# A change to a kernel

A Trainium2 kernel in Tile for eight cores. Each change is traced through the code before it is run; then its result is given, and at the end why.

## The inputs

From the reference program:

~~~python
kernel_name = 'mk_adaln_d1_jaxref_r8_e23f24'
_drawn_inputs = setup_float32
def setup_float32(seed: int=0):
    np.random.seed(seed)
    _w = jnp.asarray
    def _L0_attn_setup():
        import jax, jax.numpy as jnp
        import numpy as np
        HIDDEN = 128
        B, S = (8, 256)
        key = jax.random.key(0)
        k_in, k_w, k_b = jax.random.split(key, 3)
        inputs = jax.random.normal(k_in, (B, S, HIDDEN), dtype=jnp.float32)
        Wq = jax.random.normal(k_w, (HIDDEN, HIDDEN), dtype=jnp.float32) / np.sqrt(HIDDEN)
        bq = jax.random.normal(k_b, (HIDDEN,), dtype=jnp.float32) * 0.01
        return {'inputs': inputs, 'Wq': Wq, 'bq': bq}
    _L0_attn_in = _L0_attn_setup()
    def _L0_ffn_setup():
        import jax, jax.numpy as jnp
        import numpy as np
        B, S, H, FFN, E = (2, 256, 128, 512, 8)
        key = jax.random.key(0)
        k0, k1, k2, k3 = jax.random.split(key, 4)
        return {'hidden_states': jax.random.normal(k0, (B, S, H), dtype=jnp.float32), 'Wr': jax.random.normal(k1, (H, E), dtype=jnp.float32) * 0.02, 'br': jnp.zeros((E,), dtype=jnp.float32), 'W1': jax.random.normal(k2, (E, H, FFN), dtype=jnp.float32) * 0.02, 'W2': jax.random.normal(k3, (E, FFN, H), dtype=jnp.float32) * 0.02}
    _L0_ffn_in = _L0_ffn_setup()
    _L0_c = _w((lambda *s: np.random.randn(*s).astype(np.float32) * 0.05)(16, 128))
    _L0_wmod = _w((lambda *s: np.random.randn(*s).astype(np.float32) * 0.05)(128, 6 * 128) * 128 ** (-0.5))
    _d = {'L0_attn_inputs': _L0_attn_in['inputs'], 'L0_attn_Wq': _L0_attn_in['Wq'], 'L0_attn_bq': _L0_attn_in['bq'], 'L0_ffn_Wr': _L0_ffn_in['Wr'], 'L0_ffn_br': _L0_ffn_in['br'], 'L0_ffn_W1': _L0_ffn_in['W1'], 'L0_ffn_W2': _L0_ffn_in['W2'], 'L0_c': _L0_c, 'L0_wmod': _L0_wmod}
    _x0 = _d['L0_attn_inputs']
    _d['L0_attn_inputs'] = jax.random.normal(jax.random.fold_in(jax.random.key(0), 1), (16, 512, 128), dtype=_x0.dtype)
    del _x0
    return _d
def setup_float32(seed=0):
    import zlib
    import numpy as np
    out = dict(_drawn_inputs(seed))
    spreads = {'L0_ffn_br': (0.0, 0.8)}
    factors = {'L0_attn_bq': 8.0, 'L0_ffn_Wr': 8.0, 'L0_ffn_W1': 7.475, 'L0_ffn_W2': 7.415}
    for name, (base, spread) in spreads.items():
        noise = np.random.default_rng([zlib.crc32(name.encode()), seed]).standard_normal(out[name].shape)
        drawn = base * np.exp(spread * noise) if base else spread * noise
        out[name] = jnp.asarray(drawn.astype(out[name].dtype))
    for name, factor in factors.items():
        out[name] = (out[name] * factor).astype(out[name].dtype)
    return out
def setup_inputs():
    return {k: jnp.asarray(v).astype(jnp.bfloat16) for k, v in setup_float32(0).items()}
~~~

## The kernel

This version passes the check below.

~~~python
from concourse import mybir, bass
from concourse.bass import RemoteDMATransfer, Dst
from concourse.libnrt import get_dma_mask_from_physical, logical_to_physical_core_id, PhysicalAddress
from concourse.masks import make_identity
BF=mybir.dt.bfloat16; F32=mybir.dt.float32; F16=mybir.dt.float16; I32=mybir.dt.int32
A=mybir.ActivationFunctionType; ALU=mybir.AluOpType; AX=mybir.AxisListType
ET=mybir.EngineType
NW = 15
NS = NW * 64
def input_shard_spec():
    return {"L0_attn_inputs": (("core_a", "core_b", "hbm"), None, None), "L0_c": (("core_a", "core_b", "hbm"), None)}
def kernel(tc, ins, outs):
    nc = tc.nc
    V, S, T, G = nc.vector, nc.scalar, nc.tensor, nc.gpsimd
    x, c, wmod = ins["L0_attn_inputs"], ins["L0_c"], ins["L0_wmod"]
    Wq, bq, Wr, br = ins["L0_attn_Wq"], ins["L0_attn_bq"], ins["L0_ffn_Wr"], ins["L0_ffn_br"]
    W1, W2 = ins["L0_ffn_W1"], ins["L0_ffn_W2"]
    with tc.sbuf_pool(name="const", bufs=1) as cp, tc.sbuf_pool(name="work", bufs=2) as wp, \
            tc.psum_pool(name="pbig", bufs=3) as pb, tc.psum_pool(name="psm", bufs=2) as ps:
        xa = cp.tile([128, 2, 4, 128], BF, name="xa")
        nc.sync.dma_start(out=xa[:], in_=x[:, :, :].flatten().rearrange("(b p j h) -> p b j h", b=2, p=128, h=128))
        rows = cp.tile([3, 128], BF, name="rows")
        nc.scalar.dma_start(out=rows[0:2, :], in_=c[:, :])
        nc.scalar.dma_start(out=rows[2:3, :], in_=bq[:].rearrange("(a h) -> a h", a=1))
        wm = cp.tile([128, 768], BF, name="wm")
        nc.scalar.dma_start(out=wm[:], in_=wmod[:, :])
        wq = cp.tile([128, 128], BF, name="wq")
        nc.sync.dma_start(out=wq[:], in_=Wq[:, :])
        wr = cp.tile([128, 8], BF, name="wr")
        nc.sync.dma_start(out=wr[:], in_=Wr[:, :])
        brt = cp.tile([1, 8], BF, name="brt")
        nc.sync.dma_start(out=brt[:], in_=br[:].rearrange("(a h) -> a h", a=1))
        w1 = cp.tile([128, 8, 512], BF, name="w1")
        nc.sync.dma_start(out=w1[:], in_=W1[:, :, :].rearrange("e h f -> h e f"))
        w2 = cp.tile([128, 8, 512], BF, name="w2")
        nc.sync.dma_start(out=w2[:], in_=W2[:, :, :].rearrange("e (p c) h -> p e (c h)", p=128))
        idf = cp.tile([128, 128], F32, name="idf")
        make_identity(nc, idf[:])
        idb = cp.tile([128, 128], BF, name="idb")
        V.tensor_copy(idb[:], idf[:])
        id16 = cp.tile([128, 128], F16, name="id16")
        V.tensor_copy(id16[:], idf[:])
        onesf = cp.tile([128, 128], F32, name="onesf")
        V.memset(onesf[:], 1.0)
        onesb = cp.tile([128, 128], BF, name="onesb")
        V.memset(onesb[:], 1.0)
        ub = cp.tile([128, 128], BF, name="ub")
        G.affine_select(out=ub[:], in_=onesb[:], pattern=[[1, 128]], compare_op=ALU.is_gt, fill=0.0, base=0, channel_multiplier=-1)
        iof = cp.tile([128, NS], F16, name="iof")
        G.iota(iof[:], pattern=[[1, NS]], base=0, channel_multiplier=0, allow_small_or_imprecise_dtypes=True)
        slc = cp.tile([128, 8], F32, name="slc")
        G.iota(slc[:], pattern=[[128, 8]], base=0, channel_multiplier=1, allow_small_or_imprecise_dtypes=True)
        eo = cp.tile([128, 8], F32, name="eo")
        G.iota(eo[:], pattern=[[64, 8]], base=0, channel_multiplier=0, allow_small_or_imprecise_dtypes=True)
        eo2 = cp.tile([128, 8], F32, name="eo2")
        G.iota(eo2[:], pattern=[[-64, 8]], base=448, channel_multiplier=0, allow_small_or_imprecise_dtypes=True)
        mi = cp.tile([1, 7, 8], F32, name="mi")
        G.iota(mi[:], pattern=[[1, 7], [0, 8]], base=0, channel_multiplier=0, allow_small_or_imprecise_dtypes=True)
        rst = cp.tile([128, 4, 8], F32, name="rst")
        V.memset(rst[:], 1.0)
        V.memset(rst[:, :, 0:1], 0.0)
        ptr = ps.tile([128, 512], BF, name="sm")
        T.transpose(ptr[:, 0:3], rows[:], idb[0:3, 0:3])
        T.transpose(ptr[:, 128:256], wq[:], idb[:])
        cT = cp.tile([128, 4], F32, name="cT")
        V.tensor_copy(cT[:, 0:3], ptr[:, 0:3])
        wqT = cp.tile([128, 128], F32, name="wqT")
        S.copy(wqT[:], ptr[:, 128:256])
        bqc = cT[:, 2:3]
        th = cp.tile([128, 2], F32, name="th")
        S.activation(th[:], cT[:, 0:2], A.Tanh, scale=0.5)
        V.tensor_scalar(out=th[:], in0=th[:], scalar1=0.5, scalar2=0.5, op0=ALU.mult, op1=ALU.add)
        V.tensor_tensor(out=th[:], in0=th[:], in1=cT[:, 0:2], op=ALU.mult)
        sil = cp.tile([128, 4], BF, name="sil")
        V.tensor_copy(sil[:, 0:2], th[:])
        V.tensor_tensor(out=sil[:, 2:4], in0=th[:], in1=sil[:, 0:2], op=ALU.subtract)
        pm = ps.tile([128, 512], F32, name="sm")
        for i in (0, 1, 2, 5, 4, 3):
            T.matmul(pm[:, i * 4:i * 4 + 4], wm[:, i * 128:(i + 1) * 128], sil[:], start=True, stop=True)
        mod = cp.tile([128, 6, 2], F32, name="mod")
        modl = cp.tile([128, 6, 4], F32, name="modl")
        V.tensor_copy(modl[:].rearrange("p a b -> p (a b)"), pm[:, 0:24])
        V.tensor_tensor(out=mod[:], in0=modl[:, :, 0:2], in1=modl[:, :, 2:4], op=ALU.add)
        V.tensor_scalar(out=mod[:, 1:5:3, :], in0=mod[:, 1:5:3, :], scalar1=1.0, scalar2=None, op0=ALU.add)
        sg = cp.tile([128, 2, 2], F32, name="sg")
        gg = cp.tile([128, 2, 2], F32, name="gg")
        gs = mod[:, 2:6:3, :]
        V.tensor_scalar(out=sg[:], in0=gs, scalar1=0.0, scalar2=2.0, op0=ALU.is_ge, op1=ALU.mult)
        V.tensor_scalar(out=gg[:], in0=gs, scalar1=-1.0, scalar2=0.25, op0=ALU.mult, op1=ALU.max)
        V.tensor_tensor(out=gg[:], in0=gs, in1=gg[:], op=ALU.max)
        V.scalar_tensor_tensor(out=gs, in0=sg[:], scalar=-1.0, in1=gg[:], op0=ALU.add, op1=ALU.mult)
        M = lambda i, b: mod[:, i, b:b + 1]
        MB = lambda i, n: mod[:, i, :].rearrange("p (b o) -> p b o", o=1).to_broadcast([128, 2, n])
        def rsqrt(v, y, n):
            t = wp.tile([128, 8], I32, name="rt")
            V.tensor_single_scalar(out=t[:, 0:n], in_=v.bitcast(I32), scalar=1, op=ALU.logical_shift_right)
            V.tensor_scalar(out=y.bitcast(I32), in0=t[:, 0:n], scalar1=-1, scalar2=0x5f3759df, op0=ALU.mult, op1=ALU.add)
            q = wp.tile([128, 8], F32, name="rq")
            for _ in range(2):
                V.tensor_tensor(out=q[:, 0:n], in0=y, in1=y, op=ALU.mult)
                V.scalar_tensor_tensor(out=q[:, 0:n], in0=q[:, 0:n], scalar=-0.5, in1=v, op0=ALU.mult, op1=ALU.mult)
                V.scalar_tensor_tensor(out=y, in0=q[:, 0:n], scalar=1.5, in1=y, op0=ALU.add, op1=ALU.mult)
        st = cp.tile([128, 8, 6], F32, name="st")
        mv = cp.tile([128, 8, 2], F32, name="mv")
        for k in range(8):
            V.bn_stats(out=st[:, k, :], in_=xa[:, k // 4, k % 4, :])
            V.bn_aggr(out=mv[:, k, :], in_=st[:, k, :])
        v1 = cp.tile([128, 8], F32, name="v1")
        rs1 = cp.tile([128, 8], F32, name="rs1")
        V.tensor_scalar(out=v1[:], in0=mv[:, :, 1], scalar1=1e-5, scalar2=None, op0=ALU.add)
        rsqrt(v1[:], rs1[:], 8)
        n1 = cp.tile([128, 8, 128], BF, name="n1")
        for k in range(8):
            V.tensor_scalar(out=n1[:, k, :], in0=xa[:, k // 4, k % 4, :], scalar1=mv[:, k, 0:1], scalar2=rs1[:, k:k + 1], op0=ALU.subtract, op1=ALU.mult)
        dga = cp.tile([128, 2, 128], BF, name="dga")
        for b in range(2):
            V.tensor_scalar(out=dga[:, b, :], in0=idb[:], scalar1=M(2, b), scalar2=None, op0=ALU.mult)
        R = cp.tile([128, 2, 18], F32, name="R")
        sums = cp.tile([128, 2, 35], F32, name="sums")
        gaw = cp.tile([128, 2, 9], F32, name="gaw")
        V.memset(R[:, :, 8:9], 1.0)
        V.tensor_tensor(out=R[:, :, 0:8], in0=wr[:].rearrange("p (o e) -> p o e", o=1).to_broadcast([128, 2, 8]), in1=MB(4, 8), op=ALU.mult)
        V.tensor_tensor(out=gaw[:], in0=R[:, :, 0:9], in1=MB(2, 9), op=ALU.mult)
        pg = ps.tile([128, 512], F32, name="sm")
        T.matmul(pg[:, 0:18], wqT[:], gaw[:].rearrange("p b e -> p (b e)"), start=True, stop=True)
        gpre = pg[:, 0:18].rearrange("p (b e) -> p b e", b=2)
        V.tensor_tensor(out=R[:, :, 9:18], in0=gpre, in1=MB(1, 9), op=ALU.mult)
        V.tensor_copy(sums[:, :, 0:18], R[:])
        V.tensor_tensor(out=sums[:, :, 18:27], in0=gpre, in1=MB(0, 9), op=ALU.mult)
        V.scalar_tensor_tensor(out=sums[:, :, 18:27], in0=gaw[:], scalar=bqc, in1=sums[:, :, 18:27], op0=ALU.mult, op1=ALU.add)
        V.tensor_tensor(out=sums[:, :, 27:35], in0=wr[:].rearrange("p (o e) -> p o e", o=1).to_broadcast([128, 2, 8]), in1=MB(3, 8), op=ALU.mult)
        V.tensor_tensor(out=sums[0:1, :, 27:35], in0=sums[0:1, :, 27:35], in1=brt[:].rearrange("p (o e) -> p o e", o=1).to_broadcast([1, 2, 8]), op=ALU.add)
        V.tensor_scalar(out=sums[:, :, 0:8], in0=sums[:, :, 0:8], scalar1=-1.0 / 128, scalar2=None, op0=ALU.mult)
        Rh = cp.tile([128, 2, 2, 18], BF, name="Rh")
        V.tensor_copy(Rh[:, 0], R[:])
        V.tensor_tensor(out=Rh[:, 1], in0=R[:], in1=Rh[:, 0], op=ALU.subtract)
        gbb = cp.tile([128, 2], BF, name="gbb")
        V.tensor_copy(gbb[:], mod[:, 5, :])
        T.matmul(pg[:, 64:134], onesf[:], sums[:].rearrange("p b e -> p (b e)"), start=True, stop=True)
        for b in range(2):
            T.matmul(pg[:, 256 + b * 128:384 + b * 128], gbb[:, b:b + 1].to_broadcast([128, 128]), idb[:], start=True, stop=True)
        rb = cp.tile([128, 2, 35], F32, name="rb")
        V.tensor_copy(rb[:].rearrange("p b e -> p (b e)"), pg[:, 64:134])
        gbr = cp.tile([128, 2, 128], F32, name="gbr")
        S.copy(gbr[:].rearrange("p a h -> p (a h)"), pg[:, 256:512])
        RB = lambda b, lo, hi: rb[:, b, lo:hi].rearrange("p (o e) -> p o e", o=1).to_broadcast([128, 4, hi - lo])
        CB = lambda ap, n: ap.rearrange("p (j o) -> p j o", o=1).to_broadcast([128, 4, n])
        mine = cp.tile([128, 2, 512], BF, name="mine")
        gath = cp.tile([128, 2, 8, 512], BF, name="gath")
        scale = 128 ** -0.5
        w1v = w1[:].rearrange("p e (f c) -> p e c f", c=4)
        w2v = w2[:].rearrange("p e (c h) -> p e c h", c=4)
        def batch(b):
            xT = wp.tile([128, 512], BF, name="xT")
            px = ps.tile([128, 512], BF, name="sm")
            for j in range(4):
                T.transpose(px[:, j * 128:(j + 1) * 128], xa[:, b, j, :], idb[:])
            S.copy(xT[:], px[:])
            pt = ps.tile([128, 512], BF, name="sm")
            for j in range(4):
                T.transpose(pt[:, j * 128:(j + 1) * 128], n1[:, b * 4 + j, :], idb[:])
            hT = wp.tile([128, 512], BF, name="hT")
            S.activation(hT[:], pt[:], A.Identity, scale=M(1, b), bias=M(0, b))
            pq = ps.tile([128, 512], F32, name="sm")
            T.matmul(pq[:], wq[:], hT[:], start=True, stop=True)
            QT = wp.tile([128, 512], BF, name="QT")
            S.activation(QT[:], pq[:], A.Identity, bias=bqc)
            sT = [pb.tile([128, 2, 512], F32, name="big") for _ in range(2)]
            mx = wp.tile([128, 4], BF, name="mx")
            for j in range(4):
                T.matmul(sT[j // 2][:, j % 2, :], QT[:, j * 128:(j + 1) * 128], QT[:], start=True, stop=True)
            vx = wp.tile([128, 4, 147], BF, name="vx")
            pv = ps.tile([128, 512], F32, name="sm")
            for j in range(4):
                T.matmul(pv[:, j * 128:(j + 1) * 128], QT[:, j * 128:(j + 1) * 128], dga[:, b, :], start=True, stop=True)
            S.copy(vx[:, :, 0:128], pv[:].rearrange("p (j h) -> p j h", j=4))
            G.memset(vx[:, :, 146:147], 1.0)
            for h in range(2):
                V.tensor_reduce(out=mx[:, h * 2:h * 2 + 2], in_=sT[h][:], op=ALU.max, axis=AX.X, negate=True)
            yield
            pr = ps.tile([128, 512], F32, name="sm")
            prv = pr[:, 0:72].rearrange("p (j e) -> p j e", j=4)
            for j in range(4):
                for k in range(2):
                    T.matmul(prv[:, j, :], xT[:, j * 128:(j + 1) * 128], Rh[:, k, b, :], start=(k == 0), stop=(k == 1))
            Lk = wp.tile([128, 4, 9], F32, name="Lk")
            V.tensor_tensor(out=Lk[:], in0=prv[:, :, 0:9], in1=RB(b, 18, 27), op=ALU.add)
            vw = wp.tile([128, 4, 9], F32, name="vw")
            V.tensor_tensor(out=vw[:], in0=RB(b, 9, 18), in1=CB(mv[:, b * 4:b * 4 + 4, 0], 9), op=ALU.mult)
            V.tensor_tensor(out=vw[:], in0=prv[:, :, 9:18], in1=vw[:], op=ALU.subtract)
            V.tensor_tensor(out=vw[:], in0=vw[:], in1=CB(rs1[:, b * 4:b * 4 + 4], 9), op=ALU.mult)
            V.tensor_copy(vx[:, :, 128:137], vw[:])
            V.tensor_tensor(out=vx[:, :, 137:146], in0=vw[:], in1=vx[:, :, 128:137], op=ALU.subtract)
            for j in range(4):
                for q in range(4):
                    T.matmul(sT[j // 2][:, j % 2, q * 128:(q + 1) * 128], mx[:, q:q + 1].to_broadcast([128, 128]), idb[:], start=False, stop=True, skip_group_check=True)
            PT = wp.tile([128, 4, 512], BF, name="PT")
            for h in range(2):
                S.activation(PT[:, 2 * h:2 * h + 2, :], sT[h][:], A.Exp, scale=scale)
            po = pb.tile([128, 2, 512], F32, name="big")
            pov = po[:].rearrange("p a (c n) -> p (a c) n", c=2)
            for j in range(4):
                for k in range(4):
                    T.matmul(pov[:, j, 0:147], PT[:, k, j * 128:(j + 1) * 128], vx[:, k, :], start=(k == 0), stop=(k == 3))
            yield
            dn = wp.tile([128, 4], F32, name="dn")
            V.reciprocal(out=dn[:], in_=pov[:, :, 146])
            x2 = wp.tile([128, 4, 128], BF, name="x2")
            st2 = wp.tile([128, 4, 6], F32, name="st2")
            mv2 = wp.tile([128, 4, 2], F32, name="mv2")
            for j in range(4):
                V.scalar_tensor_tensor(out=x2[:, j, :], in0=pov[:, j, 0:128], scalar=dn[:, j:j + 1], in1=xa[:, b, j, :], op0=ALU.mult, op1=ALU.add)
                V.bn_stats(out=st2[:, j, :], in_=x2[:, j, :])
                V.bn_aggr(out=mv2[:, j, :], in_=st2[:, j, :])
            lg = wp.tile([128, 4, 9], F32, name="lg")
            ah = wp.tile([128, 4, 9], F32, name="ah")
            V.tensor_copy(ah[:], pov[:, :, 128:137])
            V.tensor_tensor(out=lg[:], in0=ah[:], in1=pov[:, :, 137:146], op=ALU.add)
            V.tensor_tensor(out=lg[:], in0=lg[:], in1=CB(dn[:], 9), op=ALU.mult)
            V.tensor_tensor(out=lg[:], in0=lg[:], in1=Lk[:], op=ALU.add)
            u9 = wp.tile([128, 4, 8], F32, name="u9")
            V.tensor_tensor(out=u9[:], in0=RB(b, 0, 8), in1=lg[:, :, 8:9].to_broadcast([128, 4, 8]), op=ALU.mult)
            l8 = wp.tile([128, 4, 8], F32, name="l8")
            V.tensor_tensor(out=l8[:], in0=lg[:, :, 0:8], in1=u9[:], op=ALU.add)
            v2 = wp.tile([128, 4], F32, name="v2")
            rs2 = wp.tile([128, 4], F32, name="rs2")
            V.tensor_scalar(out=v2[:], in0=mv2[:, :, 1], scalar1=1e-5, scalar2=None, op0=ALU.add)
            rsqrt(v2[:], rs2[:], 4)
            V.tensor_tensor(out=l8[:], in0=l8[:], in1=CB(rs2[:], 8), op=ALU.mult)
            V.tensor_tensor(out=l8[:], in0=l8[:], in1=RB(b, 27, 35), op=ALU.add)
            lm = wp.tile([128, 4], F32, name="lm")
            V.tensor_reduce(out=lm[:], in_=l8[:], op=ALU.max, axis=AX.X)
            eq = wp.tile([128, 4, 8], F32, name="eq")
            inc = wp.tile([128, 4, 8], F32, name="inc")
            mk = wp.tile([128, 4, 8], BF, name="mk")
            fl = lambda t: t[:].rearrange("p j e -> p (j e)")
            V.tensor_tensor(out=eq[:], in0=l8[:], in1=CB(lm[:], 8), op=ALU.is_equal)
            V.tensor_tensor_scan(out=fl(inc), data0=fl(rst), data1=fl(eq), initial=0.0, op0=ALU.mult, op1=ALU.add)
            V.scalar_tensor_tensor(out=mk[:], in0=inc[:], scalar=1.0, in1=eq[:], op0=ALU.is_equal, op1=ALU.mult)
            mp = wp.tile([128, 4], F32, name="mp")
            S.activation(mp[:], lm[:], A.Tanh, scale=0.5)
            yield
            pk = ps.tile([128, 512], F32, name="sm")
            pkv = pk[:, 0:32].rearrange("p (j e) -> p j e", j=4)
            for j in range(4):
                T.matmul(pk[:, 32:40], onesb[:], mk[:, j, :], start=(j == 0), stop=(j == 3))
            T.matmul(pk[:, 0:32], ub[:], fl(mk), start=True, stop=False)
            for j in range(3):
                n = 3 - j
                T.matmul(pkv[:, j + 1:4, :], onesb[:], mk[:, j:j + 1, :].to_broadcast([128, n, 8]), start=False, stop=(j == 2))
            ni = wp.tile([128, 8], I32, name="ni")
            V.tensor_scalar(out=ni[:], in0=pk[:, 32:40], scalar1=63.0, scalar2=None, op0=ALU.add)
            V.tensor_single_scalar(out=ni[:], in_=ni[:], scalar=6, op=ALU.logical_shift_right)
            nov = wp.tile([128, 8], F32, name="nov")
            V.tensor_scalar(out=nov[:], in0=ni[:], scalar1=-1.0, scalar2=0.0, op0=ALU.add, op1=ALU.max)
            oi = wp.tile([128, 8], F32, name="oi")
            V.tensor_tensor_scan(out=oi[:], data0=onesf[:, 0:8], data1=nov[:], initial=0.0, op0=ALU.mult, op1=ALU.add)
            ec = wp.tile([1, 7, 8], F32, name="ec")
            V.tensor_tensor(out=ec[:], in0=oi[0:1, :].rearrange("p (o e) -> p o e", o=1).to_broadcast([1, 7, 8]), in1=mi[:], op=ALU.is_le)
            es = wp.tile([1, 7], F32, name="es")
            V.tensor_reduce(out=es[:], in_=ec[:], op=ALU.add, axis=AX.X)
            ei = wp.tile([1, 7], I32, name="ei")
            V.tensor_scalar(out=ei[:], in0=es[:], scalar1=7.0, scalar2=None, op0=ALU.min)
            _, ev = nc.values_load_multi_w_load_instructions(ei[0:1, 0:7], engines=[ET.SP], min_val=0, max_val=7, skip_runtime_bounds_check_because="clamped on device")
            s1 = wp.tile([128, 7, 512], BF, name="s1")
            s2 = wp.tile([128, 7, 512], BF, name="s2")
            for m in range(7):
                nc.sync.dma_start(out=s1[:, m, :], in_=W1[bass.ds(ev[m], 1), :, :].rearrange("e h f -> h (e f)"))
                nc.sync.dma_start(out=s2[:, m, :], in_=W2[bass.ds(ev[m], 1), :, :].rearrange("e (p c) h -> p (e c h)", p=128))
            cE = wp.tile([128, 8], F32, name="cE")
            V.tensor_tensor(out=cE[:], in0=oi[:], in1=nov[:], op=ALU.subtract)
            V.scalar_tensor_tensor(out=cE[:], in0=cE[:], scalar=64.0, in1=eo2[:], op0=ALU.mult, op1=ALU.add)
            B8 = lambda t: t[:].rearrange("p (o e) -> p o e", o=1).to_broadcast([128, 4, 8])
            dd = wp.tile([128, 4, 8], F32, name="dd")
            V.scalar_tensor_tensor(out=dd[:], in0=pkv, scalar=64.0, in1=B8(cE), op0=ALU.is_ge, op1=ALU.mult)
            V.tensor_tensor(out=dd[:], in0=dd[:], in1=pkv, op=ALU.add)
            V.tensor_tensor(out=dd[:], in0=dd[:], in1=B8(eo), op=ALU.add)
            V.tensor_tensor(out=dd[:], in0=dd[:], in1=mk[:], op=ALU.mult)
            de = wp.tile([128, 4], F32, name="de")
            V.tensor_reduce(out=de[:], in_=dd[:], op=ALU.add, axis=AX.X)
            d16 = wp.tile([128, 4], F16, name="d16")
            V.tensor_copy(d16[:], de[:])
            n2 = wp.tile([128, 4, 128], BF, name="n2")
            pe = wp.tile([128, 4, NS], BF, name="pe")
            for j in range(4):
                V.tensor_scalar(out=n2[:, j, :], in0=x2[:, j, :], scalar1=mv2[:, j, 0:1], scalar2=rs2[:, j:j + 1], op0=ALU.subtract, op1=ALU.mult)
                V.tensor_scalar(out=pe[:, j, :], in0=iof[:], scalar1=de[:, j:j + 1], scalar2=None, op0=ALU.is_equal)
            V.tensor_scalar(out=mp[:], in0=mp[:], scalar1=0.5, scalar2=0.5, op0=ALU.mult, op1=ALU.add)
            pd = ps.tile([128, 512], F32, name="sm")
            for j in range(4):
                T.matmul(pd[:, j * 128:(j + 1) * 128], d16[:, j:j + 1].to_broadcast([128, 128]), id16[:], start=True, stop=True)
            dr = wp.tile([128, 512], F16, name="dr")
            S.copy(dr[:], pd[:])
            pX = pb.tile([128, 2, 512], F32, name="big")
            for h, w in ((0, 512), (1, NS - 512)):
                for j in range(4):
                    T.matmul(pX[:, h, 0:w], n2[:, j, :], pe[:, j, h * 512:h * 512 + w], start=(j == 0), stop=(j == 3))
            xs = wp.tile([128, NS], BF, name="xs")
            S.activation(xs[:, 0:NS], pX[:].rearrange("p a n -> p (a n)")[:, 0:NS], A.Identity, scale=M(4, b), bias=M(3, b))
            q = wp.tile([128, 8, 512], BF, name="q")
            for w in range(8):
                V.tensor_scalar(out=q[:, w, :], in0=dr[:], scalar1=slc[:, w:w + 1], scalar2=None, op0=ALU.is_equal)
            yield
            s1v = s1[:].rearrange("p e (f c) -> p e c f", c=4)
            s2v = s2[:].rearrange("p e (c h) -> p e c h", c=4)
            py = pb.tile([128, 2, 512], F32, name="big")
            for g in range(4):
                p1 = pb.tile([128, 4, 4, 64], F32, name="big")
                nwin = min(4, NW - g * 4)
                for i in range(nwin):
                    w = g * 4 + i
                    for k in range(4):
                        lw = w1v[:, w, k, :] if w < 8 else s1v[:, w - 8, k, :]
                        T.matmul(p1[:, i, k, :], lw, xs[:, w * 64:w * 64 + 64], start=True, stop=True)
                gl = wp.tile([128, 4, 4, 64], BF, name="gl")
                S.activation(gl[:, 0:nwin], p1[:, 0:nwin], A.Gelu)
                for i2 in range(2):
                    blk = g * 2 + i2
                    for k in range(4):
                        for i3 in range(2):
                            i = min(i2 * 2 + i3, nwin - 1)
                            w = g * 4 + i
                            rw = w2v[:, w, k, :] if w < 8 else s2v[:, w - 8, k, :]
                            T.matmul(py[i3 * 64:i3 * 64 + 64, blk // 4, (blk % 4) * 128:(blk % 4) * 128 + 128], gl[:, i, k, :], rw, start=(k == 0), stop=(k == 3))
            Y = wp.tile([128, 8, 128], BF, name="Y")
            for h in range(2):
                V.tensor_tensor(out=Y[:, h * 4:h * 4 + 4, :], in0=py[:, h, :].rearrange("p (j h) -> p j h", j=4), in1=gbr[:, b:b + 1, :].to_broadcast([128, 4, 128]), op=ALU.mult)
            yield
            pf = ps.tile([128, 512], F32, name="sm")
            for j in range(4):
                for w in range(8):
                    T.matmul(pf[:, j * 128:(j + 1) * 128], q[:, w, j * 128:(j + 1) * 128], Y[:, w, :], start=(w == 0), stop=(w == 7))
            for j in range(4):
                V.scalar_tensor_tensor(out=mine[:, b, j * 128:(j + 1) * 128], in0=pf[:, j * 128:(j + 1) * 128], scalar=mp[:, j:j + 1], in1=x2[:, j, :], op0=ALU.mult, op1=ALU.add)
        B = [batch(0), batch(1)]
        for b in (0, 1, 0, 1, 0, 1, 0, 1, 0, 1, 0, 1):
            next(B[b], None)
        ov = outs[0][:].flatten().rearrange("(r b p f) -> p r b f", r=8, b=2, p=128)
        with tc.collective(replica_groups=[list(range(8))], shared_outs=[gath[:]], sems=2) as cc:
            for b in range(2):
                for arm in tc.SwitchCoreId([ET.Pool, ET.SP], n=512):
                    rank = arm.logical % 8
                    base = arm.logical - rank
                    def ph(r): return logical_to_physical_core_id((base + r) % 128, arm.node_id_4, trn_type="TRN2")
                    p0 = ph(0)
                    dpa = PhysicalAddress.from_phys(p0)
                    mask = get_dma_mask_from_physical(arm.pa.phys, p0)
                    cc.remote_dma_fused([RemoteDMATransfer(dma_engine_mask=mask, src=mine[:, b, :], dsts=[Dst(gath[:, b, rank, :], rid=dpa.rid, pnc=dpa.pnc, write_sem=cc.sems[b].sem)])])
                    if rank == 0:
                        tot = sum(bin(get_dma_mask_from_physical(ph(r), p0)).count("1") for r in range(8))
                        cc.wait_inc(cc.sems[b], tot, acquire=[gath[:, b]])
                        nc.sync.dma_start(out=ov[:, :, b, :], in_=gath[:, b])
~~~

## The check

Each version is built for the chip and then run in the instruction-level simulator with its race detector on. The run must end, and the outputs must be finite and agree with the reference within bounds. A version can fail by a data race, a semaphore race, a deadlock, NaN or inf, wrong values, a read of memory that it has not written, or a refusal by the build. The simulator fills memory that was never written with NaN and refuses most reads of bytes that still belong to an earlier tile. Tile gives a tile its slot at its first write; tiles of one tag take their slots in the order in which the code first writes them, while other ready work may be reordered; a deadlock over slots is found when the kernel is built. The race detector takes semaphore waits and drains, with what follows from them, as order. Queue order serves between TensorE's matmuls and transposes, except in the row-tile case below; on another engine it does not order a compute instruction's write after an earlier compute instruction's read, whatever the distance. It also counts as data races, when nothing orders them, two engines on one PSUM bank and 32-partition quadrant, reads included; two matmuls from different row tiles of one tiling mode into one bank and quadrant; and two Pool instructions in which different Q7 cores both read or both write the same 16 partitions, the cores being counted from each operand's start partition. A wait on an engine's compute instruction covers its earlier compute instructions. Most reads of SBUF or PSUM bytes last written under another tensor's name are refused, padding included.

## Change 1, to the kernel above

~~~diff
--- before.py
+++ after.py
@@ -1,7 +1,6 @@
 from concourse import mybir, bass
 from concourse.bass import RemoteDMATransfer, Dst
 from concourse.libnrt import get_dma_mask_from_physical, logical_to_physical_core_id, PhysicalAddress
-from concourse.masks import make_identity
 BF=mybir.dt.bfloat16; F32=mybir.dt.float32; F16=mybir.dt.float16; I32=mybir.dt.int32
 A=mybir.ActivationFunctionType; ALU=mybir.AluOpType; AX=mybir.AxisListType
 ET=mybir.EngineType
@@ -34,18 +33,22 @@
         nc.sync.dma_start(out=w1[:], in_=W1[:, :, :].rearrange("e h f -> h e f"))
         w2 = cp.tile([128, 8, 512], BF, name="w2")
         nc.sync.dma_start(out=w2[:], in_=W2[:, :, :].rearrange("e (p c) h -> p e (c h)", p=128))
-        idf = cp.tile([128, 128], F32, name="idf")
-        make_identity(nc, idf[:])
-        idb = cp.tile([128, 128], BF, name="idb")
-        V.tensor_copy(idb[:], idf[:])
-        id16 = cp.tile([128, 128], F16, name="id16")
-        V.tensor_copy(id16[:], idf[:])
+        onesb = cp.tile([128, 128], BF, name="onesb")
+        V.memset(onesb[:], 1.0)
         onesf = cp.tile([128, 128], F32, name="onesf")
         V.memset(onesf[:], 1.0)
-        onesb = cp.tile([128, 128], BF, name="onesb")
-        V.memset(onesb[:], 1.0)
+        warm = pb.tile([128, 2, 512], F32, name="big")
+        for _ in range(24):
+            T.matmul(warm[:, 0, 0:128], onesb[:], onesb[:], start=True, stop=True)
+        idb = cp.tile([128, 128], BF, name="idb")
+        G.affine_select(out=idb[:], in_=onesb[:], pattern=[[1, 128]], compare_op=ALU.is_equal, fill=0.0, base=0, channel_multiplier=-1)
+        id16 = cp.tile([128, 128], F16, name="id16")
+        G.tensor_copy(id16[:], idb[:])
         ub = cp.tile([128, 128], BF, name="ub")
         G.affine_select(out=ub[:], in_=onesb[:], pattern=[[1, 128]], compare_op=ALU.is_gt, fill=0.0, base=0, channel_multiplier=-1)
+        addc = cp.tile([128, 6, 2], F32, name="addc")
+        V.memset(addc[:], 0.0)
+        V.memset(addc[:, 1:5:3, :], 1.0)
         iof = cp.tile([128, NS], F16, name="iof")
         G.iota(iof[:], pattern=[[1, NS]], base=0, channel_multiplier=0, allow_small_or_imprecise_dtypes=True)
         slc = cp.tile([128, 8], F32, name="slc")
@@ -69,25 +72,23 @@
         bqc = cT[:, 2:3]
         th = cp.tile([128, 2], F32, name="th")
         S.activation(th[:], cT[:, 0:2], A.Tanh, scale=0.5)
-        V.tensor_scalar(out=th[:], in0=th[:], scalar1=0.5, scalar2=0.5, op0=ALU.mult, op1=ALU.add)
-        V.tensor_tensor(out=th[:], in0=th[:], in1=cT[:, 0:2], op=ALU.mult)
         sil = cp.tile([128, 4], BF, name="sil")
-        V.tensor_copy(sil[:, 0:2], th[:])
-        V.tensor_tensor(out=sil[:, 2:4], in0=th[:], in1=sil[:, 0:2], op=ALU.subtract)
+        sf = cp.tile([128, 2], F32, name="sf")
+        V.scalar_tensor_tensor(out=sil[:, 0:2], in0=th[:], scalar=1.0, in1=cT[:, 0:2], op0=ALU.add, op1=ALU.mult)
+        V.scalar_tensor_tensor(out=sf[:], in0=th[:], scalar=1.0, in1=cT[:, 0:2], op0=ALU.add, op1=ALU.mult)
+        V.tensor_tensor(out=sil[:, 2:4], in0=sf[:], in1=sil[:, 0:2], op=ALU.subtract)
         pm = ps.tile([128, 512], F32, name="sm")
         for i in (0, 1, 2, 5, 4, 3):
-            T.matmul(pm[:, i * 4:i * 4 + 4], wm[:, i * 128:(i + 1) * 128], sil[:], start=True, stop=True)
+            for k in range(2):
+                T.matmul(pm[:, i * 2:i * 2 + 2], wm[:, i * 128:(i + 1) * 128], sil[:, k * 2:k * 2 + 2], start=(k == 0), stop=(k == 1))
         mod = cp.tile([128, 6, 2], F32, name="mod")
-        modl = cp.tile([128, 6, 4], F32, name="modl")
-        V.tensor_copy(modl[:].rearrange("p a b -> p (a b)"), pm[:, 0:24])
-        V.tensor_tensor(out=mod[:], in0=modl[:, :, 0:2], in1=modl[:, :, 2:4], op=ALU.add)
-        V.tensor_scalar(out=mod[:, 1:5:3, :], in0=mod[:, 1:5:3, :], scalar1=1.0, scalar2=None, op0=ALU.add)
+        V.scalar_tensor_tensor(out=mod[:], in0=pm[:, 0:12].rearrange("p (a b) -> p a b", b=2), scalar=0.5, in1=addc[:], op0=ALU.mult, op1=ALU.add)
         sg = cp.tile([128, 2, 2], F32, name="sg")
         gg = cp.tile([128, 2, 2], F32, name="gg")
         gs = mod[:, 2:6:3, :]
         V.tensor_scalar(out=sg[:], in0=gs, scalar1=0.0, scalar2=2.0, op0=ALU.is_ge, op1=ALU.mult)
-        V.tensor_scalar(out=gg[:], in0=gs, scalar1=-1.0, scalar2=0.25, op0=ALU.mult, op1=ALU.max)
-        V.tensor_tensor(out=gg[:], in0=gs, in1=gg[:], op=ALU.max)
+        V.scalar_tensor_tensor(out=gg[:], in0=gs, scalar=-1.0, in1=gs, op0=ALU.mult, op1=ALU.max)
+        V.tensor_scalar(out=gg[:], in0=gg[:], scalar1=0.25, scalar2=None, op0=ALU.max)
         V.scalar_tensor_tensor(out=gs, in0=sg[:], scalar=-1.0, in1=gg[:], op0=ALU.add, op1=ALU.mult)
         M = lambda i, b: mod[:, i, b:b + 1]
         MB = lambda i, n: mod[:, i, :].rearrange("p (b o) -> p b o", o=1).to_broadcast([128, 2, n])
@@ -100,49 +101,65 @@
                 V.tensor_tensor(out=q[:, 0:n], in0=y, in1=y, op=ALU.mult)
                 V.scalar_tensor_tensor(out=q[:, 0:n], in0=q[:, 0:n], scalar=-0.5, in1=v, op0=ALU.mult, op1=ALU.mult)
                 V.scalar_tensor_tensor(out=y, in0=q[:, 0:n], scalar=1.5, in1=y, op0=ALU.add, op1=ALU.mult)
-        st = cp.tile([128, 8, 6], F32, name="st")
-        mv = cp.tile([128, 8, 2], F32, name="mv")
-        for k in range(8):
-            V.bn_stats(out=st[:, k, :], in_=xa[:, k // 4, k % 4, :])
-            V.bn_aggr(out=mv[:, k, :], in_=st[:, k, :])
+        nm1 = cp.tile([128, 8], F32, name="nm1")
         v1 = cp.tile([128, 8], F32, name="v1")
         rs1 = cp.tile([128, 8], F32, name="rs1")
-        V.tensor_scalar(out=v1[:], in0=mv[:, :, 1], scalar1=1e-5, scalar2=None, op0=ALU.add)
-        rsqrt(v1[:], rs1[:], 8)
+        nr1 = cp.tile([128, 8], F32, name="nr1")
         n1 = cp.tile([128, 8, 128], BF, name="n1")
-        for k in range(8):
-            V.tensor_scalar(out=n1[:, k, :], in0=xa[:, k // 4, k % 4, :], scalar1=mv[:, k, 0:1], scalar2=rs1[:, k:k + 1], op0=ALU.subtract, op1=ALU.mult)
+        st = cp.tile([128, 4, 6], F32, name="st")
+        mv = cp.tile([128, 4, 2], F32, name="mv")
+        sq = cp.tile([128, 8], F32, name="sq")
+        junk = cp.tile([128, 128], BF, name="junk")
+        for k in range(4):
+            V.bn_stats(out=st[:, k, :], in_=xa[:, 0, k, :])
+        for k in range(4):
+            V.bn_aggr(out=mv[:, k, :], in_=st[:, k, :])
+        V.tensor_scalar(out=v1[:, 0:4], in0=mv[:, :, 1], scalar1=1e-5, scalar2=None, op0=ALU.add)
+        V.tensor_scalar(out=nm1[:, 0:4], in0=mv[:, :, 0], scalar1=-1.0, scalar2=None, op0=ALU.mult)
+        for k in range(4):
+            S.activation(junk[:], xa[:, 1, k, :], A.Identity, accum_out=sq[:, k:k + 1])
+        V.tensor_scalar(out=nm1[:, 4:8], in0=sq[:, 0:4], scalar1=-1.0 / 128, scalar2=None, op0=ALU.mult)
+        for k in range(4):
+            S.activation(junk[:], xa[:, 1, k, :], A.Square, bias=nm1[:, 4 + k:5 + k], accum_out=sq[:, 4 + k:5 + k])
+        V.tensor_scalar(out=v1[:, 4:8], in0=sq[:, 4:8], scalar1=1.0 / 128, scalar2=1e-5, op0=ALU.mult, op1=ALU.add)
+        for b in range(2):
+            sl = slice(b * 4, b * 4 + 4)
+            rsqrt(v1[:, sl], rs1[:, sl], 4)
+            V.tensor_tensor(out=nr1[:, sl], in0=nm1[:, sl], in1=rs1[:, sl], op=ALU.mult)
+            for k in range(b * 4, b * 4 + 4):
+                S.activation(n1[:, k, :], xa[:, b, k % 4, :], A.Identity, scale=rs1[:, k:k + 1], bias=nr1[:, k:k + 1])
         dga = cp.tile([128, 2, 128], BF, name="dga")
-        for b in range(2):
-            V.tensor_scalar(out=dga[:, b, :], in0=idb[:], scalar1=M(2, b), scalar2=None, op0=ALU.mult)
         R = cp.tile([128, 2, 18], F32, name="R")
         sums = cp.tile([128, 2, 35], F32, name="sums")
         gaw = cp.tile([128, 2, 9], F32, name="gaw")
-        V.memset(R[:, :, 8:9], 1.0)
-        V.tensor_tensor(out=R[:, :, 0:8], in0=wr[:].rearrange("p (o e) -> p o e", o=1).to_broadcast([128, 2, 8]), in1=MB(4, 8), op=ALU.mult)
-        V.tensor_tensor(out=gaw[:], in0=R[:, :, 0:9], in1=MB(2, 9), op=ALU.mult)
-        pg = ps.tile([128, 512], F32, name="sm")
-        T.matmul(pg[:, 0:18], wqT[:], gaw[:].rearrange("p b e -> p (b e)"), start=True, stop=True)
-        gpre = pg[:, 0:18].rearrange("p (b e) -> p b e", b=2)
-        V.tensor_tensor(out=R[:, :, 9:18], in0=gpre, in1=MB(1, 9), op=ALU.mult)
-        V.tensor_copy(sums[:, :, 0:18], R[:])
-        V.tensor_tensor(out=sums[:, :, 18:27], in0=gpre, in1=MB(0, 9), op=ALU.mult)
-        V.scalar_tensor_tensor(out=sums[:, :, 18:27], in0=gaw[:], scalar=bqc, in1=sums[:, :, 18:27], op0=ALU.mult, op1=ALU.add)
-        V.tensor_tensor(out=sums[:, :, 27:35], in0=wr[:].rearrange("p (o e) -> p o e", o=1).to_broadcast([128, 2, 8]), in1=MB(3, 8), op=ALU.mult)
-        V.tensor_tensor(out=sums[0:1, :, 27:35], in0=sums[0:1, :, 27:35], in1=brt[:].rearrange("p (o e) -> p o e", o=1).to_broadcast([1, 2, 8]), op=ALU.add)
-        V.tensor_scalar(out=sums[:, :, 0:8], in0=sums[:, :, 0:8], scalar1=-1.0 / 128, scalar2=None, op0=ALU.mult)
         Rh = cp.tile([128, 2, 2, 18], BF, name="Rh")
-        V.tensor_copy(Rh[:, 0], R[:])
-        V.tensor_tensor(out=Rh[:, 1], in0=R[:], in1=Rh[:, 0], op=ALU.subtract)
         gbb = cp.tile([128, 2], BF, name="gbb")
-        V.tensor_copy(gbb[:], mod[:, 5, :])
-        T.matmul(pg[:, 64:134], onesf[:], sums[:].rearrange("p b e -> p (b e)"), start=True, stop=True)
+        rb = cp.tile([128, 2, 35], F32, name="rb")
+        gbr = cp.tile([128, 2, 128], F32, name="gbr")
         for b in range(2):
-            T.matmul(pg[:, 256 + b * 128:384 + b * 128], gbb[:, b:b + 1].to_broadcast([128, 128]), idb[:], start=True, stop=True)
-        rb = cp.tile([128, 2, 35], F32, name="rb")
-        V.tensor_copy(rb[:].rearrange("p b e -> p (b e)"), pg[:, 64:134])
-        gbr = cp.tile([128, 2, 128], F32, name="gbr")
-        S.copy(gbr[:].rearrange("p a h -> p (a h)"), pg[:, 256:512])
+            V.tensor_scalar(out=dga[:, b, :], in0=idb[:], scalar1=M(2, b), scalar2=None, op0=ALU.mult)
+        def router_consts():
+            V.memset(R[:, :, 8:9], 1.0)
+            V.tensor_tensor(out=R[:, :, 0:8], in0=wr[:].rearrange("p (o e) -> p o e", o=1).to_broadcast([128, 2, 8]), in1=MB(4, 8), op=ALU.mult)
+            V.tensor_tensor(out=gaw[:], in0=R[:, :, 0:9], in1=MB(2, 9), op=ALU.mult)
+            pg = ps.tile([128, 512], F32, name="sm")
+            T.matmul(pg[:, 0:18], wqT[:], gaw[:].rearrange("p b e -> p (b e)"), start=True, stop=True)
+            gpre = pg[:, 0:18].rearrange("p (b e) -> p b e", b=2)
+            V.tensor_tensor(out=R[:, :, 9:18], in0=gpre, in1=MB(1, 9), op=ALU.mult)
+            V.tensor_copy(sums[:, :, 0:18], R[:])
+            V.tensor_tensor(out=sums[:, :, 18:27], in0=gpre, in1=MB(0, 9), op=ALU.mult)
+            V.scalar_tensor_tensor(out=sums[:, :, 18:27], in0=gaw[:], scalar=bqc, in1=sums[:, :, 18:27], op0=ALU.mult, op1=ALU.add)
+            V.tensor_tensor(out=sums[:, :, 27:35], in0=wr[:].rearrange("p (o e) -> p o e", o=1).to_broadcast([128, 2, 8]), in1=MB(3, 8), op=ALU.mult)
+            V.tensor_tensor(out=sums[0:1, :, 27:35], in0=sums[0:1, :, 27:35], in1=brt[:].rearrange("p (o e) -> p o e", o=1).to_broadcast([1, 2, 8]), op=ALU.add)
+            V.tensor_scalar(out=sums[:, :, 0:8], in0=sums[:, :, 0:8], scalar1=-1.0 / 128, scalar2=None, op0=ALU.mult)
+            V.tensor_copy(Rh[:, 0], R[:])
+            V.tensor_tensor(out=Rh[:, 1], in0=R[:], in1=Rh[:, 0], op=ALU.subtract)
+            V.tensor_copy(gbb[:], mod[:, 5, :])
+            T.matmul(pg[:, 64:134], onesf[:], sums[:].rearrange("p b e -> p (b e)"), start=True, stop=True)
+            for b in range(2):
+                T.matmul(pg[:, 256 + b * 128:384 + b * 128], gbb[:, b:b + 1].to_broadcast([128, 128]), idb[:], start=True, stop=True)
+            V.tensor_copy(rb[:].rearrange("p b e -> p (b e)"), pg[:, 64:134])
+            S.copy(gbr[:].rearrange("p a h -> p (a h)"), pg[:, 256:512])
         RB = lambda b, lo, hi: rb[:, b, lo:hi].rearrange("p (o e) -> p o e", o=1).to_broadcast([128, 4, hi - lo])
         CB = lambda ap, n: ap.rearrange("p (j o) -> p j o", o=1).to_broadcast([128, 4, n])
         mine = cp.tile([128, 2, 512], BF, name="mine")
@@ -186,8 +203,8 @@
             Lk = wp.tile([128, 4, 9], F32, name="Lk")
             V.tensor_tensor(out=Lk[:], in0=prv[:, :, 0:9], in1=RB(b, 18, 27), op=ALU.add)
             vw = wp.tile([128, 4, 9], F32, name="vw")
-            V.tensor_tensor(out=vw[:], in0=RB(b, 9, 18), in1=CB(mv[:, b * 4:b * 4 + 4, 0], 9), op=ALU.mult)
-            V.tensor_tensor(out=vw[:], in0=prv[:, :, 9:18], in1=vw[:], op=ALU.subtract)
+            V.tensor_tensor(out=vw[:], in0=RB(b, 9, 18), in1=CB(nm1[:, b * 4:b * 4 + 4], 9), op=ALU.mult)
+            V.tensor_tensor(out=vw[:], in0=prv[:, :, 9:18], in1=vw[:], op=ALU.add)
             V.tensor_tensor(out=vw[:], in0=vw[:], in1=CB(rs1[:, b * 4:b * 4 + 4], 9), op=ALU.mult)
             V.tensor_copy(vx[:, :, 128:137], vw[:])
             V.tensor_tensor(out=vx[:, :, 137:146], in0=vw[:], in1=vx[:, :, 128:137], op=ALU.subtract)
@@ -206,26 +223,29 @@
             dn = wp.tile([128, 4], F32, name="dn")
             V.reciprocal(out=dn[:], in_=pov[:, :, 146])
             x2 = wp.tile([128, 4, 128], BF, name="x2")
-            st2 = wp.tile([128, 4, 6], F32, name="st2")
-            mv2 = wp.tile([128, 4, 2], F32, name="mv2")
-            for j in range(4):
-                V.scalar_tensor_tensor(out=x2[:, j, :], in0=pov[:, j, 0:128], scalar=dn[:, j:j + 1], in1=xa[:, b, j, :], op0=ALU.mult, op1=ALU.add)
-                V.bn_stats(out=st2[:, j, :], in_=x2[:, j, :])
-                V.bn_aggr(out=mv2[:, j, :], in_=st2[:, j, :])
             lg = wp.tile([128, 4, 9], F32, name="lg")
             ah = wp.tile([128, 4, 9], F32, name="ah")
             V.tensor_copy(ah[:], pov[:, :, 128:137])
             V.tensor_tensor(out=lg[:], in0=ah[:], in1=pov[:, :, 137:146], op=ALU.add)
             V.tensor_tensor(out=lg[:], in0=lg[:], in1=CB(dn[:], 9), op=ALU.mult)
             V.tensor_tensor(out=lg[:], in0=lg[:], in1=Lk[:], op=ALU.add)
+            for j in range(4):
+                V.scalar_tensor_tensor(out=x2[:, j, :], in0=pov[:, j, 0:128], scalar=dn[:, j:j + 1], in1=xa[:, b, j, :], op0=ALU.mult, op1=ALU.add)
+            nm2 = wp.tile([128, 4], F32, name="nm2")
+            v2 = wp.tile([128, 4], F32, name="v2")
+            rs2 = wp.tile([128, 4], F32, name="rs2")
+            nr2 = wp.tile([128, 4], F32, name="nr2")
+            sq2 = wp.tile([128, 4], F32, name="sq2")
+            V.tensor_scalar(out=nm2[:], in0=lg[:, :, 8], scalar1=-1.0 / 128, scalar2=None, op0=ALU.mult)
+            for j in range(4):
+                S.activation(junk[:], x2[:, j, :], A.Square, bias=nm2[:, j:j + 1], accum_out=sq2[:, j:j + 1])
+            V.tensor_scalar(out=v2[:], in0=sq2[:], scalar1=1.0 / 128, scalar2=1e-5, op0=ALU.mult, op1=ALU.add)
             u9 = wp.tile([128, 4, 8], F32, name="u9")
             V.tensor_tensor(out=u9[:], in0=RB(b, 0, 8), in1=lg[:, :, 8:9].to_broadcast([128, 4, 8]), op=ALU.mult)
             l8 = wp.tile([128, 4, 8], F32, name="l8")
             V.tensor_tensor(out=l8[:], in0=lg[:, :, 0:8], in1=u9[:], op=ALU.add)
-            v2 = wp.tile([128, 4], F32, name="v2")
-            rs2 = wp.tile([128, 4], F32, name="rs2")
-            V.tensor_scalar(out=v2[:], in0=mv2[:, :, 1], scalar1=1e-5, scalar2=None, op0=ALU.add)
             rsqrt(v2[:], rs2[:], 4)
+            V.tensor_tensor(out=nr2[:], in0=nm2[:], in1=rs2[:], op=ALU.mult)
             V.tensor_tensor(out=l8[:], in0=l8[:], in1=CB(rs2[:], 8), op=ALU.mult)
             V.tensor_tensor(out=l8[:], in0=l8[:], in1=RB(b, 27, 35), op=ALU.add)
             lm = wp.tile([128, 4], F32, name="lm")
@@ -283,7 +303,7 @@
             n2 = wp.tile([128, 4, 128], BF, name="n2")
             pe = wp.tile([128, 4, NS], BF, name="pe")
             for j in range(4):
-                V.tensor_scalar(out=n2[:, j, :], in0=x2[:, j, :], scalar1=mv2[:, j, 0:1], scalar2=rs2[:, j:j + 1], op0=ALU.subtract, op1=ALU.mult)
+                S.activation(n2[:, j, :], x2[:, j, :], A.Identity, scale=rs2[:, j:j + 1], bias=nr2[:, j:j + 1])
                 V.tensor_scalar(out=pe[:, j, :], in0=iof[:], scalar1=de[:, j:j + 1], scalar2=None, op0=ALU.is_equal)
             V.tensor_scalar(out=mp[:], in0=mp[:], scalar1=0.5, scalar2=0.5, op0=ALU.mult, op1=ALU.add)
             pd = ps.tile([128, 512], F32, name="sm")
@@ -297,10 +317,10 @@
                     T.matmul(pX[:, h, 0:w], n2[:, j, :], pe[:, j, h * 512:h * 512 + w], start=(j == 0), stop=(j == 3))
             xs = wp.tile([128, NS], BF, name="xs")
             S.activation(xs[:, 0:NS], pX[:].rearrange("p a n -> p (a n)")[:, 0:NS], A.Identity, scale=M(4, b), bias=M(3, b))
+            yield
             q = wp.tile([128, 8, 512], BF, name="q")
             for w in range(8):
                 V.tensor_scalar(out=q[:, w, :], in0=dr[:], scalar1=slc[:, w:w + 1], scalar2=None, op0=ALU.is_equal)
-            yield
             s1v = s1[:].rearrange("p e (f c) -> p e c f", c=4)
             s2v = s2[:].rearrange("p e (c h) -> p e c h", c=4)
             py = pb.tile([128, 2, 512], F32, name="big")
@@ -324,29 +344,35 @@
                             T.matmul(py[i3 * 64:i3 * 64 + 64, blk // 4, (blk % 4) * 128:(blk % 4) * 128 + 128], gl[:, i, k, :], rw, start=(k == 0), stop=(k == 3))
             Y = wp.tile([128, 8, 128], BF, name="Y")
             for h in range(2):
-                V.tensor_tensor(out=Y[:, h * 4:h * 4 + 4, :], in0=py[:, h, :].rearrange("p (j h) -> p j h", j=4), in1=gbr[:, b:b + 1, :].to_broadcast([128, 4, 128]), op=ALU.mult)
+                S.copy(Y[:, h * 4:h * 4 + 4, :].rearrange("p j h -> p (j h)"), py[:, h, :])
             yield
             pf = ps.tile([128, 512], F32, name="sm")
             for j in range(4):
                 for w in range(8):
                     T.matmul(pf[:, j * 128:(j + 1) * 128], q[:, w, j * 128:(j + 1) * 128], Y[:, w, :], start=(w == 0), stop=(w == 7))
-            for j in range(4):
-                V.scalar_tensor_tensor(out=mine[:, b, j * 128:(j + 1) * 128], in0=pf[:, j * 128:(j + 1) * 128], scalar=mp[:, j:j + 1], in1=x2[:, j, :], op0=ALU.mult, op1=ALU.add)
-        B = [batch(0), batch(1)]
-        for b in (0, 1, 0, 1, 0, 1, 0, 1, 0, 1, 0, 1):
-            next(B[b], None)
+            fo = wp.tile([128, 4, 128], BF, name="fo")
+            for j in range(4):
+                V.scalar_tensor_tensor(out=fo[:, j, :], in0=pf[:, j * 128:(j + 1) * 128], scalar=mp[:, j:j + 1], in1=gbr[:, b, :], op0=ALU.mult, op1=ALU.mult)
+            V.tensor_tensor(out=mine[:, b, :], in0=fo[:].rearrange("p j h -> p (j h)"), in1=x2[:].rearrange("p j h -> p (j h)"), op=ALU.add)
+            send(cc, b)
         ov = outs[0][:].flatten().rearrange("(r b p f) -> p r b f", r=8, b=2, p=128)
+        def send(cc, b):
+            for arm in tc.SwitchCoreId([ET.Pool, ET.SP], n=512):
+                rank = arm.logical % 8
+                base = arm.logical - rank
+                def ph(r): return logical_to_physical_core_id((base + r) % 128, arm.node_id_4, trn_type="TRN2")
+                p0 = ph(0)
+                dpa = PhysicalAddress.from_phys(p0)
+                mask = get_dma_mask_from_physical(arm.pa.phys, p0)
+                cc.remote_dma_fused([RemoteDMATransfer(dma_engine_mask=mask, src=mine[:, b, :], dsts=[Dst(gath[:, b, rank, :], rid=dpa.rid, pnc=dpa.pnc, write_sem=cc.sems[b].sem)])])
+                if rank == 0:
+                    tot = sum(bin(get_dma_mask_from_physical(ph(r), p0)).count("1") for r in range(8))
+                    cc.wait_inc(cc.sems[b], tot, acquire=[gath[:, b]])
+                    nc.sync.dma_start(out=ov[:, :, b, :], in_=gath[:, b])
         with tc.collective(replica_groups=[list(range(8))], shared_outs=[gath[:]], sems=2) as cc:
-            for b in range(2):
-                for arm in tc.SwitchCoreId([ET.Pool, ET.SP], n=512):
-                    rank = arm.logical % 8
-                    base = arm.logical - rank
-                    def ph(r): return logical_to_physical_core_id((base + r) % 128, arm.node_id_4, trn_type="TRN2")
-                    p0 = ph(0)
-                    dpa = PhysicalAddress.from_phys(p0)
-                    mask = get_dma_mask_from_physical(arm.pa.phys, p0)
-                    cc.remote_dma_fused([RemoteDMATransfer(dma_engine_mask=mask, src=mine[:, b, :], dsts=[Dst(gath[:, b, rank, :], rid=dpa.rid, pnc=dpa.pnc, write_sem=cc.sems[b].sem)])])
-                    if rank == 0:
-                        tot = sum(bin(get_dma_mask_from_physical(ph(r), p0)).count("1") for r in range(8))
-                        cc.wait_inc(cc.sems[b], tot, acquire=[gath[:, b]])
-                        nc.sync.dma_start(out=ov[:, :, b, :], in_=gath[:, b])
+            B = [batch(0), batch(1)]
+            for b in (0, "c", 1, 0, 0, 1, 0, 1, 0, 1, 0, 1, 1):
+                if b == "c":
+                    router_consts()
+                else:
+                    next(B[b], None)
~~~

### Trace

1. The diff, hunk by hunk.
 - `make_identity` and `idf` go. `idb` comes from a Pool `affine_select`, `id16` from a Pool copy.
 - `warm`, tag "big", takes 24 matmuls. `addc` is new.
 - The silu factor 0.5 moves into `mod`. `pm` shrinks to 12 columns with a hi/lo accumulation. `modl` goes.
 - LN1: batch 0 statistics stay on VectorE and batch 1's go to ScalarE through `accum_out`. `nm1`, `nr1`, `sq`, `junk` are new, and `mv` has 4 rows.
 - The router constants become `router_consts()`.
 - LN2 takes its mean from `lg[:, :, 8]`. `st2` and `mv2` go.
 - `n2` moves to ScalarE and one `yield` moves ahead of `q`.
 - `Y` becomes a plain copy, with the gate applied in `fo`.
 - `send` is called from the generator, inside the collective, with a new stage order.

2. Identity. `affine_select` keeps `in_` where i - p is 0 and fills 0.0 elsewhere. `onesb` is memset first, so `idb` is the identity. `id16` reads `idb` on Pool from partition 0, so each Q7 core reads the 16 partitions it wrote, and Tile orders the pair. Does anything still name `idf`? `dga`, the transposes and the `mx` matmuls all use `idb`; nothing names `idf`.

3. `warm` is 4 KiB, two banks. Three "big" slots use six banks and two "sm" slots use two, eight in all. It is written only on TensorE at bank offset 0, never read, and released after its last matmul.

4. Modulation. `(th+1)*c` is twice silu. `sil[:, 0:2]` holds its bf16 part and `sil[:, 2:4]` the rest taken from `sf`. For i=0, k=0 starts columns 0:2 and k=1 adds. i=1 then starts columns 2:4 and clears the bank's bits, but group 0 is complete and the data stays. The last, i=3, writes 6:8. Then `mod` is 0.5*pm+addc, where `1:5:3` names rows 1 and 4, the same rows as before. One input is in PSUM, which is legal. `gg` is max(|g|, 0.25), equal to the old form.

5. LN1. For batch 0, `mv[:, k, :]` is aggregated for k=0..3, and `v1[:, 0:4]` and `nm1[:, 0:4]` are written from it. For batch 1, Identity writes sums into `sq[:, 0:4]`, `nm1[:, 4:8]` is their -1/128, Square with that bias fills `sq[:, 4:8]`, and `v1[:, 4:8]` follows. All eight columns are written before `rsqrt` reads each half with n=4. The Trainium skill gives ScalarE an fp32 accumulator output along the free dimension, so the bf16 `junk` does not round the sums. Rewriting `junk` is WAW on one engine, tracked by Tile. `n1` = x*rs1 - mean*rs1 is right.

6. Is an old reader of `mv` with eight rows left? `vw` now uses `nm1[:, b*4:b*4+4]` with add instead of subtract, so the sign agrees. `mv2` was also read by `n2`, now replaced by `nr2`.

7. LN2 mean. Column 8 of `R` is 1.0, so `prv[:, :, 8]` is the sum of x; column 8 of `gaw` is the gate, so the `pov` columns carry the gated attention sum, hi and lo, scaled by `dn`. Thus `lg[:, :, 8]` is the feature sum of x2 up to rounding, and -1/128 of it is the negative mean. `lg` is now complete before `nm2`. Square over `x2` with this bias gives the centred variance. The result differs from bn_stats only by small rounding.

8. Stage order: 0, c, 1, 0, 0, 1, 0, 1, 0, 1, 0, 1, 1. Batch 0 has six calls and batch 1 six, and the generator has five yields, so both finish. `router_consts` precedes the first stage 2, which reads `rb`, `Rh` and later `gbr`. Stage 1 reads `dga`, `n1`, `mod`, `bqc`, all written earlier.

9. Slots of "big", in order: warm, sT0a, sT0b, sT1a, sT1b, po0, po1, pX0, py0, four p1, pX1, py1, four p1. Three slots hold sT0a, sT0b, sT1a once `warm` is free. sT1b needs sT0a's release, after Exp of batch 0. Does that Exp need anything later? It needs `mx`, `QT` and `idb` only. po0 takes sT0b's slot. po0 is released by stage 3 of batch 0. po1 takes an sT1 slot after Exp. py0 keeps one slot while the p1 tiles rotate and are released by Gelu. pX1 follows. No cycle.

10. Slots of "sm": ptr, pm, px0, pt0, pq0, pv0, pg, px1, pt1, pq1, pv1, pr0, pr1, pk0, pd0, pk1, pd1, pf0, pf1. `pg` is read by VectorE and one ScalarE copy and needs only `wqT`, `gaw`, `sums`, `gbb`. pf0 comes after pd1, and pd1 depends only on batch 1's routing. No cycle. Work tiles that occur once per batch get a slot each.

11. Output. The gate varies over h, the free column of both `Y` and `pf`, so multiplying after the `q` matmul is equal. `fo` reads one PSUM input, `mp` already mapped to the sigmoid in stage 4, and `gbr[:, b, :]`. bf16 rounding of `fo` is minor. Block 7's duplicate rows are still written and finite, and no destination reaches 960.

12. Collective. `send` and `cc` are kernel locals bound before the sixth `next`, so the closures resolve. `send(cc, 0)` runs before stages 5 and 6 of batch 1. Can rank 0's SP wait block work that others need? It waits for sends whose source is each core's `mine[:, 0, :]`, and no core's batch 0 depends on rank 0's SP. Batch 1's expert loads are issued in stage 4, before that send in code; even behind it they would only be late. `mine[:, 1, :]` and `gath[:, 1]` are different bytes with their own semaphore `cc.sems[1]`. The counts `tot` are unchanged. Whether the builder limits compute inside `tc.collective` is in no printed line.

13. Space grows by a few KiB at most (`fo` 2 KiB over two slots) while `modl` and the wide `st` go.

14. Weighing: no printed line yields a race, cycle, unwritten read or wrong factor. The riskiest new access is the batch 0 send in the middle of batch 1's work; the separate `mine` halves and `cc.sems[b]` close it. What remains open is the unseen builder's handling of compute within the collective, and small routing changes from rounding. The forecast is a pass.

Verdict before the run: it passes the check (chance of passing: 77 in 100).

### Result

The version passed the check.

## Why change 1 passed

A near version read memory that it had not written, or went out of bounds:

~~~text
concourse.bass_interp.WorkerFailure: Worker process crashed during simulation: 1 (exit code 1), 2 (exit code 1), 3 (exit code 1), 4 (exit code 1), 5 (exit code 1), 6 (exit code 1), 7 (exit code 1), 8 (exit code 1)
Worker 1 raised RuntimeError: Attempt to read data for sbuf tensor dga_268 (id: 47) accessed memory that's uninitialized
(The other workers' errors are in this exception's `raised`, and on stderr.)
~~~

From that version to this one:

~~~diff
--- before.py
+++ after.py
@@ -137,7 +137,7 @@
         rb = cp.tile([128, 2, 35], F32, name="rb")
         gbr = cp.tile([128, 2, 128], F32, name="gbr")
+        for b in range(2):
+            V.tensor_scalar(out=dga[:, b, :], in0=idb[:], scalar1=M(2, b), scalar2=None, op0=ALU.mult)
         def router_consts():
-            for b in range(2):
-                V.tensor_scalar(out=dga[:, b, :], in0=idb[:], scalar1=M(2, b), scalar2=None, op0=ALU.mult)
             V.memset(R[:, :, 8:9], 1.0)
             V.tensor_tensor(out=R[:, :, 0:8], in0=wr[:].rearrange("p (o e) -> p o e", o=1).to_broadcast([128, 2, 8]), in1=MB(4, 8), op=ALU.mult)
~~~

The easiest place to break was the move of the router constants into `router_consts()`. The stage order is `(0, "c", 1, 0, 0, 1, ...)`, so the first stage of `batch(0)` is emitted before that call. This first stage runs `T.matmul(pv[:, j * 128:(j + 1) * 128], QT[:, j * 128:(j + 1) * 128], dga[:, b, :], start=True, stop=True)`.

What keeps it right is the loop left outside the function: `V.tensor_scalar(out=dga[:, b, :], in0=idb[:], scalar1=M(2, b), scalar2=None, op0=ALU.mult)`, emitted for both b before any generator starts. The near version had exactly this loop inside `router_consts()`. There the `pv` matmuls of batch 0 precede the write in program order, Tile has no earlier writer to order them after, and the run stopped with "Attempt to read data for sbuf tensor dga_268 (id: 47) accessed memory that's uninitialized".

The deciding rule comes from the code and the message: a tile filled by the core's own instructions must be written, in emission order, before the first matmul that reads it. Of the other tiles filled in `router_consts()`, the stages read only `Rh`, `rb` and `gbr`, and only from the second stage on, after "c"; `R`, `gaw`, `sums` and `gbb` are read only inside the function.

The trace in hindsight. The forecast was right. Step 8 decided it: "Stage 1 reads `dga`, `n1`, `mod`, `bqc`, all written earlier", though it quoted no `dga` line and the last step did not name it as the riskiest access.
Inexact: step 12, "It waits for sends": `cc.wait_inc` executes nothing by default and holds no engine; rank 0's later accesses to `gath[:, b]`, here the output DMA issued from SP, wait for the count.
False: step 12, "no core's batch 0 depends on rank 0's SP": rank 0's own batch 0 loads `xa` and its expert weights through `nc.sync`. `send(cc, 0)` reads `mine[:, 0, :]`, which is computed from those loads, so they come before that wait and the finding of no cycle stands.
False: step 9, "py0, four p1": `py` is first written after the matmuls of the first `p1` and their Gelu, so the order of first writes is one `p1`, `py`, three `p1`. With three slots this makes no cycle either.
False: step 10, `pg` "needs only `wqT`, `gaw`, `sums`, `gbb`": its matmuls also read `onesf` and `idb`, both written earlier.
Step 13 holds; `idf` (512 bytes per partition) goes as well.
The pass settles the doubts on compute inside `tc.collective` and on routing rounding, for these inputs in the simulator; the chip is not run.

To carry over. When setup code moves into a function called between generator stages, check for each tile it fills that no stage emitted before the call reads it.
